# A change to a kernel

A Trainium2 kernel in Tile for eight cores. Each change is traced through the code before it is run; then its result is given, and at the end why.

## The inputs

From the reference program:

~~~python
kernel_name = 'mk_prb_d2_jaxref_r8_4d9aff'
~~~

The reference program's inputs, by name, type and shape, before any split over the cores:

~~~text
L0_attn_x: bfloat16 [4, 1024, 256]
L0_attn_w_dq: bfloat16 [256, 96]
L0_attn_g_q: bfloat16 [96]
L0_attn_w_uq: bfloat16 [96, 3072]
L0_attn_w_dkv: bfloat16 [256, 64]
L0_attn_w_kr: bfloat16 [256, 64]
L0_attn_g_kv: bfloat16 [64]
L0_attn_w_uk: bfloat16 [64, 2048]
L0_attn_w_uv: bfloat16 [64, 2048]
L0_attn_w_o: bfloat16 [2048, 256]
L0_ffn_W0: bfloat16 [1024, 256]
L0_ffn_bias0: bfloat16 [1024]
L0_ffn_W1: bfloat16 [256, 1024]
L0_ffn_bias1: bfloat16 [256]
L1_attn_W_q: bfloat16 [256, 256]
L1_attn_W_kv: bfloat16 [256, 256]
L1_attn_W_o: bfloat16 [256, 256]
L1_ffn_gate_w: bfloat16 [256, 768]
L1_ffn_up_w: bfloat16 [256, 768]
L1_ffn_down_w: bfloat16 [768, 256]
L1_ffn_gate_scale: bfloat16 [768]
L1_ffn_up_scale: bfloat16 [768]
L1_ffn_down_scale: bfloat16 [256]
~~~

## The kernel

This version passes the check below.

~~~python
import numpy as np
import ml_dtypes
import concourse.bass as bass
from concourse import mybir
F = mybir.ActivationFunctionType
A = mybir.AluOpType
AX = mybir.AxisListType
BF = mybir.dt.bfloat16
F32 = mybir.dt.float32
NPBF = ml_dtypes.bfloat16
SCALE = 192.0 ** -0.5
ET = mybir.EngineType
PACK = [[0], [1], [7, 2], [3, 6], [5, 4]]
PITCH = 704
def _offsets():
    off = {}
    for g, js in enumerate(PACK):
        o = 0
        for j in js:
            off[j] = (g, o)
            o += 512 - 64 * j
    return off
OFF = _offsets()
def input_shard_spec():
    e = ("core_a", "core_b", "hbm")
    return {
        "L0_attn_x": (("core_a", "core_b"), None, None),
        "L0_attn_w_uq": (None, e),
        "L0_attn_w_uk": (None, e),
        "L0_attn_w_uv": (None, e),
        "L0_attn_w_o": (e, None),
        "L0_ffn_W0": (e, None),
        "L0_ffn_W1": (None, e),
        "L1_ffn_gate_w": (None, e),
        "L1_ffn_up_w": (None, e),
        "L1_ffn_down_w": (None, e),
        "L1_ffn_down_scale": (e,),
    }
def _consts():
    c = {}
    c["ident"] = np.eye(128, dtype=np.float32).astype(NPBF)
    m = np.zeros((2, 128, 64), np.float32)
    for r in range(2):
        m[r] = np.arange(128)[:, None] <= 64 * r + np.arange(64)[None, :]
    d = 64
    inv = 1.0 / 10000.0 ** (np.arange(0, d, 2, dtype=np.float32) / d)
    fr = np.outer(np.arange(1024, dtype=np.float32), inv)
    cos, sin = np.cos(fr), np.sin(fr)
    rk = np.concatenate([cos, cos, -sin, sin], axis=1)
    c["ropek"] = rk.reshape(8, 128, 128).transpose(1, 0, 2).reshape(128, 1024).astype(NPBF)
    C = np.concatenate([cos, cos], axis=1).T
    S = np.concatenate([-sin, sin], axis=1).T
    tq = np.zeros((2, 128, 2, 512), np.float32)
    for r in range(2):
        pos = (np.arange(8)[:, None] * 128 + r * 64 + np.arange(64)[None, :]).reshape(-1)
        tq[r, 0:64, 0] = C[:, pos]
        tq[r, 64:128, 0] = C[:, pos]
        tq[r, 0:64, 1] = S[:, pos]
        tq[r, 64:128, 1] = S[:, pos]
    c["byr"] = np.concatenate([tq.reshape(2, 128, 1024), m], axis=2).astype(NPBF)
    n = np.arange(16)
    R = np.zeros((16, 8))
    I = np.zeros((16, 8))
    R[:, 0] = 0.25
    I[:, 0] = 0.25 * (-1.0) ** n
    for k in range(1, 8):
        R[:, k] = np.sqrt(2) / 4 * np.cos(2 * np.pi * k * n / 16)
        I[:, k] = np.sqrt(2) / 4 * np.sin(2 * np.pi * k * n / 16)
    dft = np.zeros((128, 2, 8, 8))
    for h in range(8):
        dft[16 * h:16 * h + 16, 0, h] = R
        dft[16 * h:16 * h + 16, 1, h] = I
    HR = np.zeros((16, 8))
    HI = np.zeros((16, 8))
    HX = np.zeros((16, 8))
    HR[:, 0] = 1 / 16
    HI[:, 0] = (-1.0) ** n / 16
    for k in range(1, 8):
        t = 2 * np.pi * k * n / 16
        HR[:, k] = np.cos(t) / 16
        HI[:, k] = -np.cos(t) / 16
        HX[:, k] = np.sin(t) / 16
    idft = np.zeros((128, 3, 8, 8))
    for h in range(8):
        for i, H in enumerate((HR, HI, HX)):
            idft[16 * h:16 * h + 16, i, h] = H
    ind = np.zeros((128, 4, 8), np.float32)
    for t in range(4):
        ind[:64, t, 2 * t] = 1
        ind[64:, t, 2 * t + 1] = 1
    tri = np.arange(128)[None, :] >= np.arange(128)[:, None]
    c["misc"] = np.concatenate([dft.reshape(128, 128), idft.reshape(128, 192), ind.reshape(128, 32), tri, np.kron(np.eye(16), np.ones((8, 8)))], axis=1).astype(NPBF)
    sel = np.zeros((8, 8, 8, 8, 64), np.float32)
    for p in range(8):
        r = p & 1
        for j in range(8):
            for jp in range(8):
                if jp < 2 * (j // 2):
                    sel[p, p, jp, j] = 1
                if jp < j or (jp == j and r == 1):
                    sel[p, p ^ 1, jp, j] = 1
    sel = sel.reshape(8, 8, 2, 4, 512).transpose(0, 1, 3, 2, 4).reshape(8, 32, 1024)
    c["sel"] = sel.astype(NPBF)
    return c
def kernel(tc, ins, outs):
    nc = tc.nc
    V, S_, T, G, SP = nc.vector, nc.scalar, nc.tensor, nc.gpsimd, nc.sync
    out = outs[0]
    cst = {k: nc.inline_tensor(v, name="c_" + k) for k, v in _consts().items()}
    i = lambda n: ins[n]
    pid = SP.partition_id()
    r = SP.snap(pid % 2, min_val=0, max_val=1)
    pidv = SP.snap(pid, min_val=0, max_val=7)
    rv = V.snap(V.partition_id() % 2, min_val=0, max_val=1)
    with tc.sbuf_pool(name="w", bufs=1) as w, tc.sbuf_pool(name="d", bufs=2) as dp, tc.psum_pool(name="ps", bufs=1) as ps:
        def wt(name, shape, dt=BF):
            return w.tile(shape, dt, name=name)
        def tmp(name, shape, dt=BF, bufs=2):
            return dp.tile(shape, dt, name=name, tag=name, bufs=bufs)
        def psS():
            return ps.tile([128, 2, 512], F32, name="psS", tag="S", bufs=2)
        def psO(shape):
            return ps.tile(shape, F32, name="psO", tag="O", bufs=2)
        def psM(shape=[128, 512]):
            return ps.tile(shape, F32, name="psM", tag="m", bufs=2)
        def psMb():
            return ps.tile([128, 1024], BF, name="psMb", tag="m", bufs=2)
        AW = wt("AW", [96, 8, 384])
        CW = wt("CW", [128, 8, 960])
        GU = wt("GU", [128, 4, 768])
        BS = [wt(f"BS{h}", [32, 256]) for h in range(2)]
        ALL = [wt(f"ALL{t}", [128, 8, 256]) for t in range(4)]
        msched = tc.manual_schedule(engines={ET.PE, ET.Activation, ET.DVE, ET.Pool, ET.SP})
        msched.__enter__()
        XK = wt("XK", [128, 8, 256])
        xv = i("L0_attn_x")[0].rearrange("(j p) d -> p j d", p=128)
        wuq = wt("wuq", [96, 2, 192])
        wuk = wt("wuk", [64, 256])
        ident = wt("ident", [128, 128])
        wl = wt("wl", [128, 2, 224])
        rk = wt("rk", [128, 8, 128])
        SP.dma_start(out=XK[:, 0:4], in_=xv[:, 0:4])
        SP.dma_start(out=wuq[:].rearrange("l h c -> l (h c)"), in_=i("L0_attn_w_uq")[:, :])
        SP.dma_start(out=XK[:, 4:8], in_=xv[:, 4:8])
        S_.preload_act_table_set("natural_log_exp_and_others")
        S_.dma_start(out=ident[:], in_=cst["ident"][:, :])
        SP.dma_start(out=wuk[:], in_=i("L0_attn_w_uk")[:, :])
        for a, b, n in ((64, 128, "dkv"), (0, 64, "kr"), (128, 224, "dq")):
            SP.dma_start(out=wl[:, :, a:b], in_=i("L0_attn_w_" + n).rearrange("(k p) n -> p k n", p=128))
        S_.dma_start(out=rk[:].rearrange("p j d -> p (j d)"), in_=cst["ropek"][:, :])
        rows = wt("rows", [22, 128])
        V.memset(rows[:], 0.0)
        gkv = i("L0_attn_g_kv").rearrange("(o n) -> o n", o=1)
        G.dma_start(out=rows[0:1, 0:96], in_=i("L0_attn_g_q").rearrange("(o n) -> o n", o=1))
        G.dma_start(out=rows[1:2, 0:64], in_=gkv)
        G.dma_start(out=rows[1:2, 64:128], in_=gkv)
        G.dma_start(out=rows[2:10, :], in_=i("L0_ffn_bias0").rearrange("(n p) -> n p", p=128))
        G.dma_start(out=rows[10:16, :], in_=i("L1_ffn_gate_scale").rearrange("(n p) -> n p", p=128))
        G.dma_start(out=rows[16:22, :], in_=i("L1_ffn_up_scale").rearrange("(n p) -> n p", p=128))
        byr = wt("byr", [128, 1088])
        SP.dma_start(out=byr[:], in_=cst["byr"][bass.ds(r, 1)].rearrange("o p f -> (o p) f"))
        rq = byr[:, 0:1024].rearrange("p (a f) -> p a f", a=2)
        mask = byr[:, 1024:1088]
        w0 = wt("w0", [128, 256])
        SP.dma_start(out=w0[:], in_=i("L0_ffn_W0")[:, :])
        w1 = wt("w1", [128, 2, 128])
        SP.dma_start(out=w1[:], in_=i("L0_ffn_W1").rearrange("(k p) n -> p k n", p=128))
        wuv = wt("wuv", [64, 256])
        SP.dma_start(out=wuv[:], in_=i("L0_attn_w_uv")[:, :])
        wo = wt("wo", [128, 2, 256])
        SP.dma_start(out=wo[:], in_=i("L0_attn_w_o").rearrange("(h c) n -> c h n", c=128))
        gud = wt("gud", [128, 576])
        for q, n in enumerate(("gate", "up")):
            SP.dma_start(out=gud[:, 192 * q:192 * q + 192].rearrange("p (k n) -> p k n", k=2), in_=i(f"L1_ffn_{n}_w").rearrange("(k p) n -> p k n", p=128))
        SP.dma_start(out=gud[:, 384:576].rearrange("p (k n) -> p k n", k=6), in_=i("L1_ffn_down_w").rearrange("(k p) n -> p k n", p=128))
        dsc = wt("dsc", [128, 32])
        SP.dma_start(out=dsc[:], in_=i("L1_ffn_down_scale").rearrange("(o n) -> o n", o=1).broadcast_to([128, 32]))
        misc = wt("misc", [128, 608])
        SP.dma_start(out=misc[:], in_=cst["misc"][:, :])
        Wqk = wt("Wqk", [128, 3, 2, 256])
        for a, n in enumerate(("q", "kv", "o")):
            SP.dma_start(out=Wqk[:, a], in_=i("L1_attn_W_" + n).rearrange("(k p) n -> p k n", p=128))
        XO = wt("XO", [128, 4, 256])
        xov = i("L0_attn_x")[0].rearrange("(t s two c) d -> two s c t d", s=2, two=2, c=64)
        for s in range(2):
            SP.dma_start(out=XO[64 * s:64 * s + 64], in_=xov[bass.ds(r, 1), s].rearrange("o c t d -> (o c) t d"))
        b1 = wt("b1", [128, 256])
        SP.dma_start(out=b1[:], in_=i("L0_ffn_bias1").rearrange("(o n) -> o n", o=1).broadcast_to([128, 256]))
        sel = wt("sel", [32, 2, 512])
        SP.dma_start(out=sel[:].rearrange("p a f -> p (a f)"), in_=cst["sel"][bass.ds(pidv, 1)].rearrange("o p f -> (o p) f"))
        coll = tc.collective(replica_groups=[list(range(8))], shared_outs=[AW[:], CW[:], GU[:], BS[0][:], BS[1][:]] + [a[:] for a in ALL], sems=9)
        cc = coll.__enter__()
        def share(k, dst, src, pat):
            inc = cc.remote_dma_broadcast_einops(dst, src, remote_sem=cc.sems[k], repeat=pat)
            cc.wait_inc(cc.sems[k], inc, acquire=[dst])
        P = [wt(f"P{b}", [128, 5, 2, PITCH]) for b in range(2)]
        KV = wt("KV", [128, 8, 130])
        epsl = wt("epsl", [128, 2], F32)
        V.memset(epsl[:, 0:1], 1e-5)
        V.memset(epsl[:, 1:2], 1e-6)
        ones = wt("ones", [96, 96])
        V.memset(ones[:], 1.0)
        V.memset(KV[:, :, 128:129], 1.0)
        for b in range(2):
            V.memset(P[b][:, :, :, 0:64], 0.0)
        def rsqrt(dst, src, scale, eps, shape):
            t = tmp(f"ln{shape[1]}", shape, F32)
            if eps is None:
                S_.activation(t[:], src, F.Ln, scale=scale)
            else:
                S_.activation(t[:], src, F.Ln, scale=scale, bias=epsl[:, eps:eps + 1])
            S_.activation(dst, t[:], F.Exp, scale=-0.5)
        st = wt("st", [128, 8, 6], F32)
        mv = wt("mv", [128, 8, 2], F32)
        rs = wt("rs", [128, 8], F32)
        vec = wt("vec", [128, 22], F32)
        gk1 = wt("gk1", [128, 1], F32)
        xn = wt("xn", [128, 8, 256])
        xnT = wt("xnT", [128, 2, 1024])
        xoT = wt("xoT", [128, 2, 512])
        rkk = wt("rkk", [128, 8], F32)
        ssk = wt("ssk", [128, 8], F32)
        KT = wt("KT", [128, 1024])
        mineA = wt("mineA", [96, 384])
        uT = wt("uT", [128, 320])
        qlT = wt("qlT", [96, 512])
        lats = {}
        def stats(js):
            for j in js:
                V.bn_stats(st[:, j], XK[:, j])
        def aggr(js):
            for j in js:
                V.bn_aggr(mv[:, j], st[:, j])
        def normalise(E, js):
            for j in js:
                E.tensor_scalar(xn[:, j], XK[:, j], mv[:, j, 0:1], rs[:, j:j + 1], A.subtract, A.mult)
        def transp(h):
            for k in range(2):
                pt = psMb()
                ptv = pt[:, 0:512].rearrange("p (j c) -> p j c", j=4)
                for j in range(4 * h, 4 * h + 4):
                    T.transpose(ptv[:, j - 4 * h], xn[:, j, k * 128:(k + 1) * 128], ident[:])
                S_.copy(xnT[:, k, 512 * h:512 * h + 512], pt[:, 0:512])
        def own(h):
            V.tensor_copy(xoT[:, :, 256 * h:256 * h + 256].rearrange("p k (j o c) -> p k j o c", j=4, o=1),
                          xnT[:, :, 512 * h:512 * h + 512].rearrange("p k (j two c) -> p k j two c", j=4, two=2)[:, :, :, bass.ds(rv, 1)])
        def latents(h):
            lats[h] = psS()[:, 0]
            lv = lats[h].rearrange("p (j c) -> p j c", j=4)
            for jj in range(4):
                j = 4 * h + jj
                for k in range(2):
                    T.matmul(lv[:, jj], xnT[:, k, j * 128:(j + 1) * 128], wl[:, k, 0:128], start=(k == 0), stop=(k == 1))
        def keys(h):
            lv = lats[h].rearrange("p (j c) -> p j c", j=4)
            hs = slice(4 * h, 4 * h + 4)
            sq = tmp("sqk", [128, 4, 64])
            S_.activation(sq[:], lv[:, :, 64:128], F.Square)
            t1 = tmp("t1", [128, 4, 64])
            t2 = tmp("t2", [128, 4, 64])
            V.tensor_tensor(t1[:], lv[:, :, 0:64], rk[:, hs, 0:64], A.mult)
            V.tensor_reduce(ssk[:, hs], sq[:], AX.X, A.add)
            V.tensor_tensor(t2[:, :, 0:32], lv[:, :, 32:64], rk[:, hs, 64:96], A.mult)
            V.tensor_tensor(t2[:, :, 32:64], lv[:, :, 0:32], rk[:, hs, 96:128], A.mult)
            rsqrt(rkk[:, hs], ssk[:, hs], 1.0 / 64, 1, [128, 4])
            V.tensor_tensor(KV[:, hs, 0:64], t1[:], t2[:], A.add)
            V.tensor_tensor(KV[:, hs, 64:128], lv[:, :, 64:128], rkk[:, hs].unsqueeze(2).broadcast_to([128, 4, 64]), A.mult)
        def keysT(h):
            pt = psMb()
            for jj in range(4):
                T.transpose(pt[:, jj * 128:(jj + 1) * 128], KV[:, 4 * h + jj, 0:128], ident[:])
            S_.activation(KT[:, 512 * h:512 * h + 512], pt[:, 0:512], F.Copy, scale=gk1[:])
        qls, qsqs = {}, {}
        def q_lat(h):
            qls[h] = psO([128, 512])
            for k in range(2):
                T.matmul(qls[h][0:96, 0:256], wl[:, k, 128:224], xoT[:, k, 256 * h:256 * h + 256], start=(k == 0), stop=(k == 1))
            qsqs[h] = tmp("qsq", [96, 256])
            S_.activation(qsqs[h][:], qls[h][0:96, 0:256], F.Square)
        def q_norm(h):
            qs = psM()
            T.matmul(qs[0:96, 0:256], ones[:], qsqs[h][:], start=True, stop=True)
            rqq = tmp("rqq", [96, 256], F32)
            S_.activation(rqq[:], qs[0:96, 0:256], F.Ln, scale=1.0 / 96, bias=epsl[0:96, 1:2])
            S_.activation(rqq[:], rqq[:], F.Exp, scale=-0.5)
            V.scalar_tensor_tensor(qlT[:, 256 * h:256 * h + 256], qls[h][0:96, 0:256], vec[0:96, 0:1], rqq[:], A.mult, A.mult)
        Q = wt("Q", [128, 8, 2, 512])
        oT = wt("oT", [128, 8, 512])
        rec = wt("rec", [128, 16, 4], F32)
        tt_ = {}
        def q_pe(p, c=slice(0, 512), E=None):
            t12 = tmp("t12", [128, 2, 512])
            prs = []
            for a in range(2):
                pr = psM()
                T.matmul(pr[:, 0:c.stop - c.start], AW[:, p, 128 * a:128 * a + 128], qlT[:, c], start=True, stop=True)
                prs.append(pr)
            for a in range(2):
                V.tensor_tensor(t12[:, a, c], prs[a][:, 0:c.stop - c.start], rq[:, a, c], A.mult)
            for hh in range(2):
                (E or G).tensor_tensor(Q[0:64, p, hh, c], t12[64 * hh:64 * hh + 64, 0, c], t12[64 * hh:64 * hh + 64, 1, c], A.add)
        def q_ab(p):
            ab = psM()
            T.matmul(ab[:], AW[:, p, 256:384], qlT[:], start=True, stop=True)
            S_.copy(Q[64:128, p, 0], ab[0:64])
            V.tensor_copy(Q[64:128, p, 1], ab[64:128])
        def scores(p, g):
            Pb = P[p % 2]
            js = PACK[g]
            sp = psS()
            n = 0
            for j in js:
                N = 512 - 64 * j
                for hh in range(2):
                    T.matmul(sp[:, hh, n:n + N], KT[:, j * 128:(j + 1) * 128], Q[:, p, hh, 64 * j:512], start=True, stop=True)
                n += N
            S_.activation(Pb[:, g, :, 64:64 + n], sp[:, :, 0:n], F.Exp, scale=SCALE)
            if len(js) == 1:
                v = Pb[:, g, :, 64:128]
                V.tensor_tensor(v, v, mask.unsqueeze(1).broadcast_to([128, 2, 64]), A.mult)
            else:
                d = 512 - 64 * js[0]
                v = Pb[:, g, :, 64:64 + 2 * d].rearrange("p h (b c) -> p h b c", b=2)[:, :, :, 0:64]
                V.tensor_tensor(v, v, mask.unsqueeze(1).unsqueeze(1).broadcast_to([128, 2, 2, 64]), A.mult)
        def pv(p, hh):
            Pb = P[p % 2]
            O = psO([128, 4, 65])
            for t in range(4):
                for j in range(2 * t + 2):
                    g, o = OFF[j]
                    c0 = 64 + o + 128 * t - 64 * j
                    T.matmul(O[:, t], Pb[:, g, hh, c0:c0 + 128], KV[:, j, 64:129], start=(j == 0), stop=(j == 2 * t + 1))
            if hh == 0:
                tt_[p] = tmp("ON", [128, 4, 128])
            rc = rec[:, 2 * p + hh]
            V.reciprocal(rc, O[:, :, 64])
            V.tensor_tensor(tt_[p][:, :, 64 * hh:64 * hh + 64], O[:, :, 0:64], rc.unsqueeze(2).broadcast_to([128, 4, 64]), A.mult)
        def o_T(p):
            pt = psMb()
            for t in range(4):
                T.transpose(pt[:, t * 128:(t + 1) * 128], tt_[p][:, t], ident[:])
            V.tensor_copy(oT[:, p], pt[:, 0:512])
        stats(range(4))
        aggr(range(4))
        rsqrt(rs[:, 0:4], mv[:, 0:4, 1], 1.0, 0, [128, 4])
        pa = psMb()
        for h in range(2):
            T.transpose(pa[:, h * 96:h * 96 + 96], wuq[:, h, 0:128], ident[0:96, 0:96])
            T.transpose(pa[:, 192 + h * 64:256 + h * 64], wuk[:, h * 128:h * 128 + 128], ident[0:64, 0:64])
        S_.copy(uT[:], pa[:, 0:320])
        G.tensor_copy(mineA[:, 0:128].rearrange("l (g c) -> l g c", g=2), wuq[:, :, 128:192])
        G.tensor_copy(mineA[:, 128:256].rearrange("l (g s c) -> l g s c", g=2, s=2)[:, :, 0], wuq[:, :, 160:192])
        G.tensor_copy(mineA[:, 128:256].rearrange("l (g s c) -> l g s c", g=2, s=2)[:, :, 1], wuq[:, :, 128:160])
        pw = psM()
        for h in range(2):
            T.matmul(pw[0:96, h * 64:h * 64 + 64], uT[:, h * 96:h * 96 + 96], uT[:, 192 + h * 64:256 + h * 64], start=True, stop=True)
        S_.copy(mineA[:, 256:384], pw[0:96, 0:128])
        stats([4])
        normalise(V, (0, 1))
        normalise(G, (2, 3))
        share(0, AW[:], mineA[:], "R p f -> S p R f")
        stats((5, 6, 7))
        aggr(range(4, 8))
        transp(0)
        rsqrt(rs[:, 4:8], mv[:, 4:8, 1], 1.0, 0, [128, 4])
        normalise(V, (4, 5))
        normalise(G, (6, 7))
        own(0)
        latents(0)
        q_lat(0)
        pv_ = psM()
        T.matmul(pv_[:, 0:22], rows[:], ident[0:22, 0:22], start=True, stop=True)
        V.tensor_copy(vec[:], pv_[:, 0:22])
        V.memset(gk1[0:64], 1.0)
        V.tensor_copy(gk1[64:128], vec[64:128, 1:2])
        gkf = vec[:, 1:2]
        keys(0)
        q_norm(0)
        transp(1)
        own(1)
        latents(1)
        q_lat(1)
        keysT(0)
        q_norm(1)
        q_pe(0, slice(0, 256), V)
        keys(1)
        q_pe(0, slice(256, 512), V)
        q_ab(0)
        keysT(1)
        mineC = wt("mineC", [128, 960])
        mineG = wt("mineG", [128, 384])
        wuvT = wt("wuvT", [128, 128])
        GW = wt("GW", [128, 2, 2, 2, 128])
        HW = wt("HW", [128, 3, 256])
        WoT = wt("WoT", [128, 2, 256])
        dft, idft = misc[:, 0:128], misc[:, 128:320].rearrange("p (a f) -> p a f", a=3)
        ind, tri = misc[:, 320:352].rearrange("p (t f) -> p t f", t=4), misc[:, 352:480]
        hblk = misc[:, 480:608]
        def prep_a():
            pt = psMb()
            for k in range(2):
                T.transpose(pt[:, k * 128:(k + 1) * 128], w0[:, k * 128:(k + 1) * 128], ident[:])
                T.transpose(pt[:, 256 + k * 128:384 + k * 128], w1[:, k], ident[:])
                T.transpose(pt[:, 512 + k * 64:576 + k * 64], wuv[:, k * 128:k * 128 + 128], ident[0:64, 0:64])
            V.tensor_copy(wuvT[:], pt[:, 512:640])
            V.tensor_copy(mineC[:, 0:512], pt[:, 0:512])
        def prep_b():
            po = psO([128, 512])
            for g in range(2):
                T.matmul(po[64 * g:64 * g + 64, 0:256], wuvT[:, 64 * g:64 * g + 64], wo[:, g], start=True, stop=True)
            V.tensor_scalar(mineC[:, 512:768], po[:, 0:256], gkf, None, A.mult)
        def prep_fp8():
            mt = wt("mt", [128, 576])
            V.tensor_scalar(mt[:].bitcast(mybir.dt.uint16), gud[:].bitcast(mybir.dt.uint16), 0x7F80, None, A.bitwise_and)
            V.tensor_scalar(mt[:], mt[:], 2.0 ** -6, 1.5 * 2.0 ** 20, A.max, A.mult)
            f = wt("ft", [128, 576], F32)
            G.tensor_tensor(f[:], gud[:], mt[:], A.add)
            G.tensor_tensor(mineG[:], f[:, 0:384], mt[:, 0:384], A.subtract)
            G.tensor_tensor(f[:, 384:576], f[:, 384:576], mt[:, 384:576], A.subtract)
            fd = f[:, 384:576].rearrange("p (k n) -> p k n", k=6)
            G.tensor_tensor(fd, fd, vec[:, 16:22].unsqueeze(2).broadcast_to([128, 6, 32]), A.mult)
            G.tensor_tensor(mineC[:, 768:960].rearrange("p (k n) -> p k n", k=6), fd, dsc[:].unsqueeze(1).broadcast_to([128, 6, 32]), A.mult)
        def prep_gw(ty):
            pg = psO([128, 512])
            for m in range(2):
                for k in range(2):
                    T.matmul(pg[:, (m * 2 + k) * 128:(m * 2 + k) * 128 + 128], Wqk[:, ty, k, m * 128:(m + 1) * 128], dft, start=True, stop=True)
            for m in range(2):
                V.tensor_copy(GW[:, m, ty].rearrange("p ri (k f) -> p k ri f", k=2), pg[:, m * 256:(m + 1) * 256].rearrange("p (k ri f) -> p k ri f", k=2, ri=2))
        def prep_wo():
            pt = psMb()
            for k in range(2):
                for m in range(2):
                    T.transpose(pt[:, k * 256 + m * 128:k * 256 + m * 128 + 128], Wqk[:, 2, m, k * 128:(k + 1) * 128], ident[:])
            V.tensor_copy(WoT[:].rearrange("p k n -> p (k n)"), pt[:, 0:512])
        def prep_hw(ty):
            ph = psO([128, 512])
            for k in range(2):
                T.matmul(ph[64 * k:64 * k + 64, 0:256], idft[:, ty], WoT[:, k], start=True, stop=True)
            V.tensor_copy(HW[:, ty], ph[:, 0:256])
        for p in range(8):
            scores(p, 0)
            if p < 7:
                q_pe(p + 1)
            if p == 0:
                prep_fp8()
            scores(p, 1)
            if p > 0:
                pv(p - 1, 0)
            else:
                prep_a()
            scores(p, 2)
            if p < 7:
                q_ab(p + 1)
            if p > 1:
                o_T(p - 2)
            if p == 0:
                prep_b()
            scores(p, 3)
            if p > 0:
                pv(p - 1, 1)
            else:
                prep_gw(0)
                prep_gw(1)
                share(1, CW[:], mineC[:], "R p f -> S p R f")
            scores(p, 4)
            if p == 1:
                prep_wo()
                for ty in range(3):
                    prep_hw(ty)
                share(2, GU[:].rearrange("p k (R c) -> p k R c", R=8), mineG[:].rearrange("p (k c) -> p k c", k=4), "R p k c -> S p k R c")
            if p == 2:
                G.tensor_tensor(XO[:], XO[:], b1[:].unsqueeze(1).broadcast_to([128, 4, 256]), A.add)
        DT = wt("DT", [128, 8, 512])
        def ffn0(nn):
            pd = psS()
            for e in range(2):
                for k in range(2):
                    T.matmul(pd[:, e], CW[:, 2 * nn + e, k * 128:(k + 1) * 128], xoT[:, k], start=(k == 0), stop=(k == 1))
            for e in range(2):
                n = 2 * nn + e
                S_.activation(DT[:, n], pd[:, e], F.Gelu, bias=vec[:, 2 + n:3 + n])
        o_T(6)
        ffn0(0)
        pv(7, 0)
        ffn0(1)
        pv(7, 1)
        ffn0(2)
        o_T(7)
        ffn0(3)
        S_.preload_act_table_set("natural_log_exp_and_others")
        x1 = wt("x1", [128, 4, 256], F32)
        st2 = wt("st2", [128, 4, 6], F32)
        mv2 = wt("mv2", [128, 4, 2], F32)
        rs2 = wt("rs2", [128, 4], F32)
        xn2 = wt("xn2", [128, 4, 256])
        xn2T = wt("xn2T", [128, 2, 512])
        KH = wt("KH", [128, 4, 256])
        qT = wt("qT", [128, 2, 2, 256])
        fT = wt("fT", [128, 6, 512])
        cumS = wt("cumS", [128, 2, 2, 256])
        pr = wt("pr", [128, 2, 4, 256])
        OUT = wt("OUT", [128, 4, 256])
        acc, acc2, ktm, qtm = {}, {}, {}, {}
        def e_down(h):
            acc[h] = psS()
            for n in range(8):
                for u in range(2):
                    t = 2 * h + u
                    T.matmul(acc[h][:, u, 0:256], DT[:, n, t * 128:(t + 1) * 128], CW[:, n, 256:512], start=(n == 0), stop=False)
        def proj(t):
            for p in range(8):
                T.matmul(acc[t // 2][:, t % 2, 0:256], oT[:, p, t * 128:(t + 1) * 128], CW[:, p, 512:768], start=False, stop=(p == 7))
        def resid(h):
            ts = slice(2 * h, 2 * h + 2)
            V.tensor_tensor(x1[:, ts], acc[h][:, :, 0:256], XO[:, ts], A.add)
            for t in (2 * h, 2 * h + 1):
                V.bn_stats(st2[:, t], x1[:, t])
            for t in (2 * h, 2 * h + 1):
                V.bn_aggr(mv2[:, t], st2[:, t])
            rsqrt(rs2[:, ts], mv2[:, ts, 1], 1.0, 0, [128, 2])
        def ln2(h):
            for E, t in ((V, 2 * h), (G, 2 * h + 1)):
                E.tensor_scalar(xn2[:, t], x1[:, t], mv2[:, t, 0:1], rs2[:, t:t + 1], A.subtract, A.mult)
        def ln2T(h):
            pt = psMb()
            ptv = pt[:, 0:512].rearrange("p (k u c) -> p k u c", k=2, u=2)
            for u in range(2):
                for k in range(2):
                    T.transpose(ptv[:, k, u], xn2[:, 2 * h + u, k * 128:(k + 1) * 128], ident[:])
            S_.copy(xn2T[:, :, 256 * h:256 * h + 256], pt[:, 0:512].rearrange("p (k c) -> p k c", k=2))
        def kv_mm(h):
            ktm[h] = psM([128, 2, 256])
            for u in range(2):
                for k in range(2):
                    t = 2 * h + u
                    T.matmul(ktm[h][:, u], xn2T[:, k, t * 128:(t + 1) * 128], GW[:, k, 1].rearrange("p b c -> p (b c)"), start=(k == 0), stop=(k == 1))
            sq = tmp("sq2", [128, 512])
            S_.activation(sq[:], ktm[h][:], F.Square)
            n2 = tmp("n2", [128, 32], F32)
            V.tensor_reduce(n2[:].rearrange("p (a h) -> p a h", a=2), sq[:].rearrange("p (a ri h f) -> p a h ri f", a=2, ri=2, h=16), AX.XY, A.add)
            return n2
        def kv_norm(h, n2):
            rn = tmp("rn", [128, 32], F32)
            rsqrt(rn[:], n2[:], 1.0, None, [128, 32])
            for u in range(2):
                V.tensor_tensor(KH[:, 2 * h + u].rearrange("p (ri h f) -> p ri h f", ri=2, h=16), ktm[h][:, u].rearrange("p (ri h f) -> p ri h f", ri=2, h=16),
                                rn[:, u * 16:(u + 1) * 16].unsqueeze(1).unsqueeze(3).broadcast_to([128, 2, 16, 8]), A.mult)
        def q_mm(h):
            qtm[h] = psO([128, 2, 256])
            for ri in range(2):
                for k in range(2):
                    T.matmul(qtm[h][:, ri], GW[:, k, 0, ri], xn2T[:, k, 256 * h:256 * h + 256], start=(k == 0), stop=(k == 1))
            sq = tmp("sq3", [128, 2, 256])
            S_.activation(sq[:], qtm[h][:], F.Square)
            return sq
        def q_fin(h, sq):
            pn = psM()
            for ri in range(2):
                T.matmul(pn[:, 0:256], hblk, sq[:, ri], start=(ri == 0), stop=(ri == 1))
            rh = tmp("rh", [128, 256], F32)
            S_.activation(rh[:], pn[:, 0:256], F.Ln)
            S_.activation(rh[:], rh[:], F.Exp, scale=-0.5)
            V.tensor_tensor(qT[:, h], qtm[h][:], rh[:].unsqueeze(1).broadcast_to([128, 2, 256]), A.mult)
        def sums(h):
            pb = psM()
            for t in (2 * h, 2 * h + 1):
                T.matmul(pb[0:4, 0:256], ind[:, t, 4 * h:4 * h + 4], KH[:, t], start=(t == 2 * h), stop=(t == 2 * h + 1))
            bs = wt(f"bs{h}", [4, 256])
            V.tensor_copy(bs[:], pb[0:4, 0:256])
            share(3 + h, BS[h][:], bs[:], "R p f -> S (R p) f")
        def ffn1_mm(h, nn):
            pg = psS()
            for e in range(2):
                n = 2 * nn + e
                for q in range(2):
                    for k in range(2):
                        T.matmul(pg[:, e, 256 * q:256 * q + 256], GU[:, 2 * q + k, n * 128:(n + 1) * 128], xn2T[:, k, 256 * h:256 * h + 256], start=(k == 0), stop=(k == 1))
            return pg
        def ffn1_act(h, nn, pg):
            sg = tmp("sg", [128, 2, 256])
            for e in range(2):
                n = 2 * nn + e
                S_.activation(sg[:, e], pg[:, e, 0:256], F.Silu, scale=vec[:, 10 + n:11 + n])
            V.tensor_tensor(fT[:, 2 * nn:2 * nn + 2, 256 * h:256 * h + 256], pg[:, :, 256:512], sg[:], A.mult)
        def running(h):
            cum = psM([128, 2, 256])
            for ri in range(2):
                for b in range(h + 1):
                    T.matmul(cum[:, ri], BS[b][:, ri * 128:(ri + 1) * 128], sel[:, b, 256 * h:256 * h + 256], start=(b == 0), stop=False, skip_group_check=True)
                for t in range(2):
                    T.matmul(cum[:, ri, t * 128:(t + 1) * 128], KH[:, 2 * h + t, ri * 128:(ri + 1) * 128], tri, start=False, stop=True, skip_group_check=True)
            S_.copy(cumS[:, h], cum[:])
            V.tensor_tensor(pr[:, h, 0:2], cumS[:, h], qT[:, h], A.mult)
            V.tensor_tensor(pr[:, h, 2], cumS[:, h, 1], qT[:, h, 0], A.mult)
            V.tensor_tensor(pr[:, h, 3], cumS[:, h, 0], qT[:, h, 1], A.mult)
        def down(t):
            a = psO([128, 512])[:, 0:256]
            acc2[t] = a
            for n in range(6):
                T.matmul(a.rearrange("p (R c) -> p R c", R=8), fT[:, n, t * 128:(t + 1) * 128], CW[:, :, 768 + 32 * n:800 + 32 * n], start=(n == 0), stop=False)
        ov = out.rearrange("b (t s two c) d -> t s two c b d", t=4, s=2, two=2)
        def finish(t):
            h, u = t // 2, t % 2
            for c in range(4):
                T.matmul(acc2[t], pr[:, h, c, u * 128:u * 128 + 128], HW[:, min(c, 2)], start=False, stop=(c == 3))
            V.tensor_tensor(OUT[:, t], acc2[t], x1[:, t], A.add)
            share(5 + t, ALL[t][:], OUT[:, t], "R p f -> S p R f")
        def store(t):
            av = ALL[t][:].rearrange("p (b two) d -> p two b d", two=2)
            for s in range(2):
                for two in range(2):
                    (SP if s == 0 or t < 2 else S_).dma_start(out=ov[t, s, two], in_=av[64 * s:64 * s + 64, two])
        e_down(0)
        proj(0)
        proj(1)
        resid(0)
        e_down(1)
        ln2(0)
        proj(2)
        ln2T(0)
        proj(3)
        resid(1)
        n20 = kv_mm(0)
        sq0 = q_mm(0)
        kv_norm(0, n20)
        ln2(1)
        g0 = ffn1_mm(0, 0)
        q_fin(0, sq0)
        sums(0)
        ln2T(1)
        n21 = kv_mm(1)
        sq1 = q_mm(1)
        g1 = ffn1_mm(0, 1)
        kv_norm(1, n21)
        q_fin(1, sq1)
        sums(1)
        ffn1_act(0, 0, g0)
        g2 = ffn1_mm(0, 2)
        ffn1_act(0, 1, g1)
        g3 = ffn1_mm(1, 0)
        ffn1_act(0, 2, g2)
        running(0)
        down(0)
        down(1)
        ffn1_act(1, 0, g3)
        finish(0)
        finish(1)
        g4 = ffn1_mm(1, 1)
        g5 = ffn1_mm(1, 2)
        store(0)
        ffn1_act(1, 1, g4)
        running(1)
        ffn1_act(1, 2, g5)
        store(1)
        down(2)
        down(3)
        finish(2)
        finish(3)
        store(2)
        store(3)
        msched.__exit__(None, None, None)
        coll.__exit__(None, None, None)
~~~

## The check

Each version is built for the chip and then run in the instruction-level simulator with its race detector on. The run must end, and the outputs must be finite and agree with the reference within bounds. A version can fail by a data race, a semaphore race, a deadlock, NaN or inf, wrong values, a read of memory that it has not written, or a refusal by the build. The simulator fills memory that was never written with NaN and refuses most reads of bytes that still belong to an earlier tile. Tile gives a tile its slot at its first write; tiles of one tag take their slots in the order in which the code first writes them, while other ready work may be reordered; a deadlock over slots is found when the kernel is built.

## Change 1, to the kernel above

~~~diff
--- before.py
+++ after.py
@@ -340,6 +340,65 @@
             for t in range(4):
                 T.transpose(pt[:, t * 128:(t + 1) * 128], tt_[p][:, t], ident[:])
             V.tensor_copy(oT[:, p], pt[:, 0:512])
+        one = wt("one", [128, 1], F32)
+        V.memset(one[:], 1.0)
+        def row_check():
+            ok = wt("ok", [128, 64], F32)
+            rf = rec[:].rearrange("p a t -> p (a t)")
+            V.tensor_scalar(ok[:], rf, 1e-30, None, A.is_ge)
+            V.scalar_tensor_tensor(ok[:], rf, 1e30, ok[:], A.is_le, A.mult)
+            cnt = wt("cnt", [128, 1], F32)
+            V.tensor_reduce(cnt[:], ok[:], AX.X, A.add)
+            pc = psM()
+            T.matmul(pc[0:1, 0:1], one[:], cnt[:], start=True, stop=True)
+            good = wt("good", [1, 1], mybir.dt.int32)
+            V.tensor_copy(good[:], pc[0:1, 0:1])
+            return good
+        def slow_attention():
+            MB = P[1][:].rearrange("p g h c -> p (g h c)")[:, 1024:1536].bitcast(F32)
+            V.memset(MB[0:64], 0.0)
+            V.memset(MB[64:128], 1.0)
+            pm = psM()
+            T.matmul(pm[0:64, 0:128], mask, ident[:], start=True, stop=True)
+            T.matmul(pm[64:128, 0:128], mask, ident[:], start=True, stop=True)
+            V.tensor_copy(MB[0:64, 0:128], pm[0:64, 0:128])
+            V.tensor_copy(MB[64:128, 128:256], pm[64:128, 0:128])
+            V.tensor_scalar(MB, MB, 1.0, 1e30, A.subtract, A.mult)
+            sp = psS()
+            flat = [b[:].rearrange("p g h c -> p (g h c)") for b in P]
+            for p in range(8):
+                on = tmp("ON", [128, 4, 128])
+                for hh in range(2):
+                    for t in range(4):
+                        N = 256 * t + 256
+                        spf = sp[:].rearrange("p a f -> p (a f)")
+                        for a in range((N + 511) // 512):
+                            w_ = min(512, N - 512 * a)
+                            T.matmul(sp[:, a, 0:w_], Q[:, p, hh, 128 * t:128 * t + 128], KT[:, 512 * a:512 * a + w_], start=True, stop=True)
+                        sS = flat[0][:, 0:2048].bitcast(F32)
+                        if t:
+                            V.tensor_copy(sS[:, 0:N - 256], spf[:, 0:N - 256])
+                        V.tensor_tensor(sS[:, N - 256:N], spf[:, N - 256:N], MB, A.add)
+                        mx = tmp("mx", [128, 1], F32)
+                        V.tensor_reduce(mx[:], sS[:, 0:N], AX.X, A.max)
+                        V.tensor_scalar(mx[:], mx[:], -SCALE, None, A.mult)
+                        Pq = flat[0][:, 2048:3072]
+                        S_.activation(Pq[:, 0:N], sS[:, 0:N], F.Exp, scale=SCALE, bias=mx[:])
+                        pt = psMb()
+                        for j in range(2 * t + 2):
+                            T.transpose(pt[:, 128 * j:128 * j + 128], Pq[:, 128 * j:128 * j + 128], ident[:])
+                        PT = flat[1][:, 0:1024]
+                        S_.copy(PT[:, 0:N], pt[:, 0:N])
+                        O = psO([128, 512])
+                        for j in range(2 * t + 2):
+                            T.matmul(O[:, 0:65], PT[:, 128 * j:128 * j + 128], KV[:, j, 64:129], start=(j == 0), stop=(j == 2 * t + 1))
+                        rc = tmp("rc", [128, 1], F32)
+                        V.reciprocal(rc[:], O[:, 64:65])
+                        V.tensor_scalar(on[:, t, 64 * hh:64 * hh + 64], O[:, 0:64], rc[:], None, A.mult)
+                pt = psMb()
+                for t in range(4):
+                    T.transpose(pt[:, t * 128:(t + 1) * 128], on[:, t], ident[:])
+                V.tensor_copy(oT[:, p], pt[:, 0:512])
         stats(range(4))
         aggr(range(4))
         rsqrt(rs[:, 0:4], mv[:, 0:4, 1], 1.0, 0, [128, 4])
@@ -487,6 +546,7 @@
         pv(7, 1)
         ffn0(2)
         o_T(7)
+        good = row_check()
         ffn0(3)
         S_.preload_act_table_set("natural_log_exp_and_others")
         x1 = wt("x1", [128, 4, 256], F32)
@@ -612,6 +672,9 @@
                 for two in range(2):
                     (SP if s == 0 or t < 2 else S_).dma_start(out=ov[t, s, two], in_=av[64 * s:64 * s + 64, two])
         e_down(0)
+        gv = nc.values_load(good[0:1, 0:1], engines=[ET.PE, ET.Activation, ET.DVE], min_val=0, max_val=8192)
+        with tc.If(gv < 8192):
+            slow_attention()
         proj(0)
         proj(1)
         resid(0)
~~~

### Trace

1. The diff, hunk by hunk.
 - Hunk 1 defines `one` ([128,1] F32, memset by V) plus `row_check` and `slow_attention`. `row_check` touches `ok`, `cnt`, `good`, `rec` and one tile of tag "m". `slow_attention` touches both `P` buffers, tags S, O, m and "ON", new tags "mx" and "rc", and `oT`.
 - Hunk 2 calls `row_check()` between `o_T(7)` and `ffn0(3)`.
 - Hunk 3, after `e_down(0)`, loads `good` into registers on PE, Activation and DVE. It then runs `slow_attention()` under `tc.If(gv < 8192)`, before `proj(0)`.

2. Who writes what `row_check` reads?
 - `rec` is [128,16,4]. `pv(p, hh)` writes `rec[:, 2 * p + hh]`: index 0 for (0,0), 7 for (3,1), 15 for (7,1).
 - In the loop, trip p calls `pv(p - 1, 0)` and `pv(p - 1, 1)`, so pairs 0 to 6 are done by its end. `pv(7, 0)` and `pv(7, 1)` follow, both before `row_check`.
 - All 64 columns are therefore written, and none is NaN from unwritten memory.
 - `rec` and `ok` carry the new reads through tracked tiles, and the second V instruction reading `ok` has an ordinary read-after-write edge. The language removes that burden from the kernel.

3. Is the count exact, and is it legal?
 - `ok` is 1.0 where `rf >= 1e-30`, then is multiplied by `rf <= 1e30`. With every row in range, `cnt` is 64.0 per partition.
 - `T.matmul(pc[0:1, 0:1], one[:], cnt[:], start=True, stop=True)` has K=128, M=1, N=1, both operands fp32 in SBUF, output fp32 in PSUM. The sum is 128 × 64 = 8192, exact in fp32.
 - `V.tensor_copy(good[:], pc[0:1, 0:1])` reads PSUM and writes int32 to SBUF, and 8192 is below 2^24, within the exactness limit the Trainium skill's VectorE page states for integers.
 - `max_val=8192` admits the value. The `scalar_tensor_tensor` inputs all start at partition 0, so the two-quadrant hazard does not arise.

4. Which way does the branch go?
 - A reciprocal outside [1e-30, 1e30] needs a denominator of zero, infinity or an extreme size.
 - The passing kernel uses the same exponentials without a maximum and agrees with the reference, so the denominators are finite and moderate. The diagonal mask leaves each query at least its own key, so the sum is positive.
 - 8192 < 8192 is false, and the block is skipped on all cores. The body must still build, and its dependencies must hold on the skipped path.

5. Could tag S deadlock?
 - Tag S has two slots. The order of first writes is `ffn0(2)`, `ffn0(3)`, `acc[0]`, `sp`, `acc[1]`.
 - `acc[0]` takes the slot freed by the Gelu of `ffn0(2)`, and `sp` that of `ffn0(3)`. `acc[1]` needs `sp` released, and its last reader is inside the block.
 - `acc[0]` stays open through the block, as `proj(0)` must add to it. That is two live tiles in two slots, with no third wanted before the block ends.
 - No cycle forms.

6. Could the block disturb the open accumulation in `acc[0]`?
 - `acc[0][:, u, 0:256]` lies in two banks, one per u, started at n == 0 with `stop=False`.
 - `sp` has its own two banks, and the Trainium skill's PSUM page confines what a `first_mm` clears to its own bank and written quadrants. Tags O and m are other banks again.
 - The group survives on either path.

7. Tags m and O.
 - `pc` takes an m slot after `o_T(7)` and is freed by the copy to `good`. Inside, `pm`, then one `pt` per (p, hh, t), then a closing `pt` per p, each read before two further m tiles are needed.
 - O alternates per t, each freed by `tensor_scalar` into `on`. The `pv(7, …)` tiles were freed by V earlier.
 - "ON" has two slots; `tt_[6]` and `tt_[7]` were last read in `o_T(6)` and `o_T(7)`.
 - Every wait points backwards in issue order.

8. Shapes and overlaps in the body.
 - A flattened `P` holds 5·2·704 = 7040 bf16. `sS` is elements 0:2048 of `P[0]`, or 1024 fp32, and `Pq` is 2048:3072. `PT` is 0:1024 of `P[1]`, and `MB` is 1024:1536, or 256 fp32. None overlap.
 - t=0: N=256, one matmul, `sS[:, 0:256]` from the add. t=2: N=768, matmuls of 512 and 256, a copy of 0:512, then the add on 512:768. t=3: N=1024, two of 512.
 - `pt` is [128,1024] bf16 = 2048 bytes, one bank, and t=3 fills it with eight transposes.
 - `MB` rows 0:64 get the transposed mask in columns 0:128 and zero after; rows 64:128 get ones, then the mask. That matches query blocks 2t and 2t+1.
 - The mask matmuls write partitions 0:64 and 64:128, legal column positions. The V add takes one PSUM input and one SBUF input. The exponential's bias is a [128,1] fp32 operand.
 - The body is sound even if entered.

9. Do old and new users of `P` and `oT` conflict?
 - `pv(7, 1)` is the last other reader of the `P` buffers, and V has consumed its result before `good` exists. `oT` is written by `o_T(7)` before and read by `proj` after.
 - Tile tracks the write inside the block as a conditional producer. The printed lines show no engine other than PE, Activation and DVE in the body, matching the `engines` list. No G or SP instruction sits inside.
 - How the builder emits the branch under `manual_schedule` is not shown, and the Trainium skill does not say.

10. Does the branch upset activation tables or collectives?
 - The preload of `natural_log_exp_and_others` comes before the block. The body uses only Exp and copies, and the skill's ScalarE page lists that set as holding exp, with copy in every set.
 - `share` calls 3 to 8 all come after the block, outside it, and shares 0 to 2 precede it. No increment is conditional, so `cc.sems` counts do not change.

11. Space.
 - The existing tiles come to about 207,400 bytes per partition, of which `P` is 28,160, Q 16,384, `ALL` 16,384 and CW 15,360.
 - New tiles are `ok` 256 and `one`, `cnt`, `good`, two `mx` and two `rc` of 4 bytes each, padded to perhaps 32: about 256 + 7·32 = 480 bytes.
 - The sum, near 207,900, is under the roughly 212,992 usable, though within 5 KiB or so.

12. Weighing.
 - No race, slot cycle, unwritten read or illegal operand was found, and the skipped path leaves the arithmetic as it was.
 - The riskiest new access is the conditional write of `oT` before `proj`, together with the register load of `good`. `V.tensor_copy(good[:], pc[0:1, 0:1])` closes the load, and the tracked `oT` tile closes the write.
 - The residual risk is a builder rule on branches under a manual schedule. The forecast is a pass.

Verdict before the run: it passes the check (chance of passing: 66 in 100).

### Result

The version passed the check.

## Why change 1 passed

A near version deadlocked:

~~~text
concourse.bass_interp.DeadlockException: Deadlock detected!
Tile psS_1298 (needed by I-1288, BassTileConditionalBlock from kernel.py::676) is waiting for a slot of tag 'S' of pool 'ps' (bufs=2); only 1 of that tag's slots is held (by psS_1259), but this control-flow block can't start until as many are free as its body uses.
If the tiles on a line above must be live at the same time, raise bufs= for their tag or give some of them another tag.
Core 0, ins I-2905, InstMatmult from kernel.py::573 deadlocked waiting for instruction I-1497, InstTensorCopy from kernel.py::401 to complete in instruction I-2905
[cut]
~~~

From that version to this one:

~~~diff
--- before.py
+++ after.py
@@ -365,4 +365,5 @@
             V.tensor_copy(MB[64:128, 128:256], pm[64:128, 0:128])
             V.tensor_scalar(MB, MB, 1.0, 1e30, A.subtract, A.mult)
+            sp = psS()
             flat = [b[:].rearrange("p g h c -> p (g h c)") for b in P]
             for p in range(8):
@@ -371,5 +372,4 @@
                     for t in range(4):
                         N = 256 * t + 256
-                        sp = psS()
                         spf = sp[:].rearrange("p a f -> p (a f)")
                         for a in range((N + 511) // 512):
~~~

The likeliest break was tag "S" at the new branch. `acc[h] = psS()` in `e_down(0)` opens an accumulation with `stop=False`, and `proj(0)` and `proj(1)` add to it only after `with tc.If(gv < 8192):`. One of the two "S" slots therefore stays held across the block.

The rule comes from the message: the "control-flow block can't start until as many are free as its body uses". The near version had `sp = psS()` inside the `t` loop. Its body used both slots in rotation and needed two free, but "only 1 of that tag's slots is held (by psS_1259)", leaving one. `psS_1259` can only be `acc[0]`: every earlier "S" tile is freed by its own last reader, which does not wait for the block. Its release needs `proj`, which comes after the block, so the build found a cycle.

Here `sp = psS()` stands once before `for p in range(8):`. All 64 trips reuse one tile, the body needs one slot, and one is free.

Tags "m" and "O" use two slots each in the body, but nothing is held there at entry: `V.tensor_copy(good[:], pc[0:1, 0:1])` ends `pc`, and the `pv(7, …)` tiles were read before. The reciprocals in `rec` are most likely all in range, so the arm is most likely skipped. Nothing shown says that the arm's own arithmetic was run.

On a chip. No chip run of this version is shown, and a pass in the simulator leaves that open.

The trace in hindsight. The forecast was right. Step 5 decided it: `acc[0]` plus one hoisted `sp`, "two live tiles in two slots". It lacked the entry rule, that the block waits for as many free slots as its body uses beyond those its own tiles already hold. Step 7's test, "each read before two further m tiles are needed", is true but not enough for a block, since a rotation of that kind deadlocked the near version on "S". Tags "m" and "O" pass because no slot of theirs is held at entry.

The recounted space, 207,460 bytes before the change, agrees with step 11.

Step 9 left the branch under `manual_schedule` open; the result settles that it builds. It does not settle step 8's "sound even if entered".

To carry over. When a Tile `If` is put between the opening and the closing of a PSUM accumulation, count for each tag the slots the body uses, less those its own tiles already hold, against those free at entry. A tile made on every trip inside the block uses up to all `bufs` slots, and one hoisted tile uses one.
